# A change to a kernel

A Trainium2 kernel in raw Bass. Each change is traced through the code before it is run; then its result is given, and at the end why.

## The inputs

From the reference program:

~~~python
kernel_name = 'mk_hybrid_d1_jaxref_r8_ed8d17'
~~~

The reference program's inputs, by name, type and shape:

~~~text
L0_attn_a_hidden_states: float32 [2, 2048, 128]
L0_attn_a_Wq: float32 [1024, 128]
L0_attn_a_bq: float32 [1024]
L0_attn_a_Wk: float32 [1024, 128]
L0_attn_a_bk: float32 [1024]
L0_attn_a_Wv: float32 [1024, 128]
L0_attn_a_bv: float32 [1024]
L0_attn_a_Wo: float32 [128, 1024]
L0_attn_a_bo: float32 [128]
L0_attn_b_W: float32 [128, 384]
L0_ffn_w_router: float32 [128, 8]
L0_ffn_w1: float32 [8, 128, 512]
L0_ffn_b1: float32 [8, 512]
L0_ffn_w2: float32 [8, 512, 128]
L0_ffn_b2: float32 [8, 128]
~~~

## The kernel

This version passes the check below. Parts that the changes do not touch are left out, as marked.

~~~python
from contextlib import ExitStack
import concourse.bass as bass
from concourse import mybir
F32 = mybir.dt.float32
U32 = mybir.dt.uint32
I32 = mybir.dt.int32
F32R = mybir.dt.float32r
ALU = mybir.AluOpType
ACT = mybir.ActivationFunctionType
AX_X = mybir.AxisListType.X
P = 128
BATCH, SEQ, HID = 2, 2048, 128
TILES = BATCH * SEQ // P
SB_TILES = 4
SB = SB_TILES * P
NSB = TILES // SB_TILES
SB_PER_BATCH = NSB // BATCH
EPS = 1e-5
HEADS, HD = 16, 64
CHUNKS = HEADS * HD // P
QBUF = 4
NEG = -1e30
EXPERTS, FFN, TOPK = 8, 512, 2
STEP = 8
HCHUNKS = FFN // P
# ... lines 26 to 34 left out
MASKED = 2.0 ** 53
BTILES = SEQ // P
START = 1
class Memory:
    def __init__(self, nc, ctx):
        self.nc, self.ctx = nc, ctx
    def sb(self, name, shape, dt=F32):
        return self.ctx.enter_context(self.nc.sbuf_tensor(name, shape, dt))
    def psum(self, name, shape, dt=F32):
        return self.ctx.enter_context(self.nc.psum_tensor(name, shape, dt))
    def sem(self, name):
        return self.ctx.enter_context(self.nc.semaphore(name))
class Chain:
    def __init__(self, eng, sem):
        self.eng, self.sem, self.base, self.n = eng, sem, 0, 0
    def enter(self, start, i, per):
        self.base, self.n = start + i * per, 0
    def mark(self, ins):
        self.n += 1
        return ins.then_inc(self.sem, 1)
    def wait(self):
        self.eng.wait_ge(self.sem, START + self.base + self.n)
    def link(self, ins):
        self.mark(ins)
        self.wait()
def stand_alone(eng, s):
    eng.sem_inc(s.s_passed, 1)
NORM = "chain var std xn tp"
ROUTE = NORM + " xs xc lg sh ex both cnt slot total"
EXPERT = "t xT xl w1 w2 h gelu y yb yo"
SIGNALS = {
    "norm0": NORM + " xT high",
# ... lines 67 to 74 stand in the diff
    nc.gpsimd.memset(s.masks[:, :, :], 0.0).then_inc(s.s_mask, 1)
    pool.wait_ge(s.s_mask, 1)
    nc.gpsimd.affine_select(out=s.masks[:, :, 0:P], in_=s.masks[:, :, 0:P], compare_op=ALU.is_ge, fill=NEG,
                            base=0, pattern=[[0, SB_PER_BATCH], [1, P]], channel_multiplier=-1)
    nc.gpsimd.affine_select(out=s.masks[:, :, P:], in_=s.masks[:, :, P:], compare_op=ALU.is_ge, fill=NEG,
                            base=0, pattern=[[0, SB_PER_BATCH], [-1, P]], channel_multiplier=1).then_inc(s.s_mask, 1)
    pool.wait_ge(s.s_mask, 2)
    nc.gpsimd.tensor_copy(s.mask[:, :], s.masks[:, 1, :]).then_inc(s.s_mask, 1)
    pool.wait_ge(s.s_mask, 3)
    nc.gpsimd.memset(s.masks[:, 0, 0:P], NEG)
    nc.gpsimd.memset(s.K[:, :, :], 0.0)
    nc.gpsimd.memset(s.V[:, :, :, :, :], 1.0)
def fetch_outputs(sp, s, got):
    parts = s.yt.rearrange("(r t p) d -> r p t d", r=TOPK, p=P)
# ... lines 89 to 98 stand in the diff
    with ExitStack() as ctx:
        m = Memory(nc, ctx)
        stats = m.sb(f"stats{tag}", [P, TILES, 6])
        mean = m.sb(f"mean{tag}", [P, TILES])
        rstd = m.sb(f"rstd{tag}", [P, TILES])
        tmp = m.sb(f"tmp{tag}", [P, 6, TILES])
        tp = m.psum(f"tp{tag}", [P, 2, SB])
        S = s.signals[f"norm{tag}"]
        xn = m.sb(f"xn{tag}", [P, 2, SB_TILES, P])
        if collect:
            got = m.sb(f"got{tag}", [P, TOPK, TILES, P])
# ... lines 110 to 114 left out
        if collect:
            @block.sync
            def _(sp):
                fetch_outputs(sp, s, got)
        @block.vector
        def _(dve):
            ch = Chain(dve, S["chain"])
            def statistics(i):
# ... lines 123 to 139 left out
                nc.vector.tensor_scalar(tmp[:, 5, r], tmp[:, 4, r], EPS, None, ALU.add).then_inc(S["var"], 1)
            def normalise(i):
                r = tiles(i)
                dve.wait_ge(S["std"], START + i + 1)
                ch.link(nc.vector.reciprocal(rstd[:, r], tmp[:, 0, r]))
                if i >= 2:
                    dve.wait_ge(S["tp"], START + i - 1)
                for k in range(SB_TILES):
                    t = i * SB_TILES + k
                    ins = nc.vector.tensor_scalar(normalised(i)[:, k, :], s.x[:, t, :], mean[:, t:t + 1],
                                                  rstd[:, t:t + 1], ALU.subtract, ALU.mult)
                ins.then_inc(S["xn"], 1)
# ... lines 152 to 157 left out
        def _(act):
            if first:
                act.wait_ge(s.s_wqkvo, 64)
                for w, high in ((s.wq, s.wqh), (s.wk, s.wkh)):
                    nc.scalar.copy(high[:, :, :], w[:, :, :]).then_inc(S["high"], 1)
            for i in range(NSB + 1):
                if i < NSB:
                    act.wait_ge(S["var"], START + i + 1)
                    nc.scalar.activation(tmp[:, 0, tiles(i)], tmp[:, 5, tiles(i)], ACT.Sqrt).then_inc(S["std"], 1)
                if i > 0:
                    act.wait_ge(S["tp"], START + i)
                    nc.scalar.copy(s.xT[:, (i - 1) * SB:i * SB], tp[:, (i - 1) % 2, :]).then_inc(S["xT"], 1)
        @block.tensor
        def _(pe):
            pe.wait_ge(s.s_const, CONSTS)
            for i in range(NSB):
                pe.wait_ge(S["xn"], START + i + 1)
                if i >= 2:
                    pe.wait_ge(S["xT"], START + i - 1)
# ... lines 177 to 179 left out
        if first:
            @block.gpsimd
            def _(pool):
# ... lines 183 to 186 left out
class Router:
    LINKS = 30
    def __init__(self, nc, m, s, tag, bufs, primed, where=lambda g: g):
        self.nc, self.s, self.S, self.nth, self.bufs, self.primed = nc, s, s.signals[f"norm{tag}"], tag // 2, bufs, primed
        self.where = where
        small = [P, SB_TILES, EXPERTS]
        def sb(name, shape, dt=F32):
            return m.sb(f"r{tag}_{name}", shape, dt)
        self.put = [m.sem(f"r_put{tag}{k}") for k in range(bufs)]
        self.stats = sb("stats", [P, SB_TILES, 6])
        self.mean, self.rstd = (sb(n, [P, SB_TILES]) for n in ("mean", "rstd"))
        self.tmp = sb("tmp", [P, 6, SB_TILES])
        self.xs = sb("xs", [P, SB])
        self.xw = sb("xw", [P, bufs, TOPK, SB_TILES, ROW])
        self.sh, self.ex, self.pr, self.top, self.tf, self.both, self.place = (
            sb(n, small) for n in "sh ex pr top tf both place".split())
        self.ti = sb("ti", small, U32)
        self.red = sb("red", [P, 3, SB_TILES])
        self.hot, self.picked = (sb(n, [P, TOPK, SB_TILES, EXPERTS]) for n in ("hot", "picked"))
        self.acc = sb("acc", [P, SB_TILES + 1, EXPERTS])
        self.slotf = sb("slotf", [P, TOPK, SB_TILES])
        self.slot = sb("slot", [P, bufs, TOPK, SB_TILES], U32)
        self.few = sb("few", [P, 7, EXPERTS])
        self.fewi = sb("fewi", [P, 2, EXPERTS], I32)
    def buf(self, g):
        return g % self.bufs if isinstance(g, int) else 0
    def hold(self, eng, signal, value):
        eng.wait_ge(signal, value)
        if not isinstance(value, int):
            stand_alone(eng, self.s)
    def tile(self, g, t):
        return self.s.x[:, bass.ds(self.where(g) * SB_TILES + t, 1), :].rearrange("p o d -> p (o d)")
    def start(self, dve):
        self.ch = Chain(dve, self.S["chain"])
    def begin(self, dve, g):
        self.ch = Chain(dve, self.S["chain"])
        self.ch.enter(0, g, self.LINKS)
    def link(self, ins, alone=False):
        self.ch.link(ins)
        if alone and not isinstance(self.ch.base, int):
            stand_alone(self.ch.eng, self.s)
    def statistics(self, dve, g):
        nc, tmp, stats = self.nc, self.tmp, self.stats
# ... lines 230 to 238 left out
        self.link(nc.vector.scalar_tensor_tensor(tmp[:, 4, :], tmp[:, 2, :], 1.0 / HID, tmp[:, 3, :], ALU.mult, ALU.add))
        nc.vector.tensor_scalar(tmp[:, 5, :], tmp[:, 4, :], EPS, None, ALU.add).then_inc(self.S["var"], 1)
    def root(self, act, g):
        act.wait_ge(self.S["var"], START + g + 1)
        self.nc.scalar.activation(self.tmp[:, 0, :], self.tmp[:, 5, :], ACT.Sqrt).then_inc(self.S["std"], 1)
    def normalise(self, dve, g):
        self.hold(dve, self.S["std"], START + g + 1)
        self.link(self.nc.vector.reciprocal(self.rstd[:, :], self.tmp[:, 0, :]))
        if self.primed or g >= self.bufs:
            self.hold(dve, self.put[self.buf(g)],
                      16 * self.primed + 16 * TOPK * SB_TILES * (g // self.bufs if isinstance(g, int) else g))
        for t in range(SB_TILES):
            ins = self.nc.vector.tensor_scalar(
# ... lines 252 to 257 stand in the diff
            ins = self.nc.tensor.transpose(tp[:, t * P:(t + 1) * P], self.xw[:, self.buf(g), 0, t, 0:HID], self.s.ident[:, :])
        ins.then_inc(self.S["tp"], 1)
    def read(self, act, g, tp):
        act.wait_ge(self.S["tp"], START + g + 1)
        self.nc.scalar.copy(self.xs[:, :], tp).then_inc(self.S["xs"], 1)
    def logits(self, pe, g, lg):
        pe.wait_ge(self.S["xs"], START + g + 1)
        for t in range(SB_TILES):
            ins = self.nc.tensor.matmul(lg[:, t * EXPERTS:(t + 1) * EXPERTS], self.xs[:, t * P:(t + 1) * P],
                                        self.s.w_router[:, :], start=True, stop=True)
        ins.then_inc(self.S["lg"], 1)
    def shift(self, dve, g, lg):
        self.hold(dve, self.S["lg"], START + g + 1)
        logits = lg.rearrange("p (t e) -> p t e", e=EXPERTS)
        self.link(self.nc.vector.tensor_reduce(self.red[:, 0, :], logits, AX_X, ALU.max))
        self.nc.vector.tensor_tensor(self.sh[:, :, :], logits, self.red[:, 0, :].unsqueeze(2).to_broadcast(
            [P, SB_TILES, EXPERTS]), ALU.subtract).then_inc(self.S["sh"], 1)
    def exponentials(self, act, g):
        act.wait_ge(self.S["sh"], START + g + 1)
        self.nc.scalar.activation(self.ex[:, :, :], self.sh[:, :, :], ACT.Exp).then_inc(self.S["ex"], 1)
    def order(self, dve, g):
        nc, red, wide = self.nc, self.red, [P, SB_TILES, EXPERTS]
# ... lines 280 to 284 left out
        for t in range(SB_TILES):
            ins = nc.vector.max(self.top[:, t, :], self.pr[:, t, :])
        self.link(ins, alone=True)
    def choose(self, dve, g):
        nc, wide, copy = self.nc, [P, SB_TILES, EXPERTS], self.nc.vector.tensor_copy
        for t in range(SB_TILES):
            ins = nc.vector.max_index(self.ti[:, t, :], self.top[:, t, :], self.pr[:, t, :])
        self.ch.mark(ins)
        for k in range(TOPK):
            self.ch.mark(copy(self.xw[:, self.buf(g), k, :, HID + 1], self.top[:, :, k]))
        self.link(copy(self.xw[:, self.buf(g), :, :, HID].bitcast(U32), self.s.ids[:, :, bass.ts(self.where(g), SB_TILES)]))
        self.link(copy(self.tf[:, :, :], self.ti[:, :, :]))
        self.ch.mark(nc.vector.tensor_tensor(self.hot[:, 0, :, :], self.s.iota[:, :].unsqueeze(1).to_broadcast(wide),
                                             self.tf[:, :, 0:1].to_broadcast(wide), ALU.is_equal))
# ... lines 299 to 304 stand in the diff
        dve.sem_inc(self.S["both"], 1)
    def count(self, pe, g, cnt):
        pe.wait_ge(self.S["both"], START + g + 1)
        self.nc.tensor.matmul(cnt, self.s.before[:, :], self.both[:, :, :].rearrange("p t e -> p (t e)"),
                              start=True, stop=False)
        self.nc.tensor.matmul(cnt, self.s.ones[:, :], self.acc[:, 0:SB_TILES, :].rearrange("p t e -> p (t e)"),
                              start=False, stop=True).then_inc(self.S["cnt"], 1)
    def assign(self, dve, g, cnt):
        nc, wide = self.nc, [P, SB_TILES, EXPERTS]
        self.hold(dve, self.S["cnt"], START + g + 1)
        self.ch.mark(nc.vector.tensor_copy(self.acc[:, 0, :], self.acc[:, SB_TILES, :]))
        self.link(nc.vector.tensor_tensor(self.place[:, :, :], cnt.rearrange("p (t e) -> p t e", e=EXPERTS),
                                          self.s.base[:, :].unsqueeze(1).to_broadcast(wide), ALU.add))
    def slots(self, dve, g):
# ... lines 319 to 322 left out
        nc.vector.tensor_copy(self.slot[:, self.buf(g), :, :], self.slotf[:, :, :]).then_inc(self.S["slot"], 1)
        assert isinstance(g, int) or self.ch.n == self.LINKS, self.ch.n
    def nothing(self, pool):
        pool.wait_ge(self.s.s_zero, 1)
        self.nc.gpsimd.indirect_dma_start(
            out=self.s.yt, out_offset=bass.IndirectOffsetOnAxis(ap=self.s.zeros[:, HID:HID + 1].bitcast(U32), axis=0),
            in_=self.s.zeros[:, 0:HID], in_offset=None, bounds_check=TOPK * TILES * P - 1,
            oob_is_err=False).then_inc(self.put[0], 16)
    def second(self, pool, g):
        self.hold(pool, self.S["xn"], START + g + 1)
        rows = self.xw[:, self.buf(g), :, :, :]
        self.nc.gpsimd.tensor_copy(rows[:, 1, :, 0:HID], rows[:, 0, :, 0:HID]).then_inc(self.S["xc"], 1)
    def scatter(self, pool, g, tiles):
        rows = self.s.xg[self.nth].rearrange("j p d -> (j p) d")
        self.hold(pool, self.S["xc"], START + g + 1)
        self.hold(pool, self.S["slot"], START + g + 1)
        for t in tiles:
            for r in range(TOPK):
                self.nc.gpsimd.indirect_dma_start(
                    out=rows, out_offset=bass.IndirectOffsetOnAxis(ap=self.slot[:, self.buf(g), r, t:t + 1], axis=0),
                    in_=self.xw[:, self.buf(g), r, t, :], in_offset=None).then_inc(self.put[self.buf(g)], 16)
    def scattered(self, pool):
        for put in self.put:
            pool.wait_ge(put, 16 * self.primed + 16 * TOPK * TILES // self.bufs)
# ... lines 347 to 349 left out
    def table(self, dve, total, past, skip, emf):
        nc, s, few, fewi, copy = self.nc, self.s, self.few, self.fewi, self.nc.vector.tensor_copy
        ch = self.ch
# ... lines 353 to 374 left out
def tail_stage(nc, sems, s, rt):
    with ExitStack() as ctx:
# ... lines 377 to 381 left out
        cnt = m.psum("r_cnt", [P, SB])
        total = m.psum("r_total", [P, SB])
        S = rt.S
# ... lines 385 to 388 left out
        def _(sp):
            for to, of in s.late:
                sp.dma_start(to, of).then_inc(s.s_late, 16)
        @block.vector
        def _(dve):
# ... lines 394 to 408 left out
        def _(act):
# ... lines 410 to 413 left out
            for e in range(EXPERTS):
                nc.scalar.copy(s.w1h[:, e, :], s.w1[:, e, :]).then_inc(S["high"], 1)
        @block.tensor
        def _(pe):
# ... lines 418 to 422 left out
        def _(pool):
# ... lines 424 to 426 left out
def window_stage(nc, sems, s, rt):
    with ExitStack() as ctx:
# ... lines 429 to 432 left out
        K, V, masks, mask = s.K, s.V, s.masks, s.mask
# ... lines 434 to 437 left out
        ls, rs = (m.sb(n, [P, 2, SB_TILES, 2]) for n in ("ls", "rs"))
# ... lines 439 to 444 left out
        pt = m.psum("pt", [P, 2, 2, 2, P])
        po = m.psum("po", [P, 2, SB])
        pout = m.psum("pout", [P, SB_TILES, P])
        S = s.signals["window"]
# ... lines 449 to 453 left out
        ROOT, TURN, LOGITS, EXPS, COUNT = (2, 2), (3, 2), (3, 3), (4, 0), (5, 2)
        few = ps[:, 0, 2 * P:2 * P + SB_TILES * EXPERTS]
# ... lines 456 to 460 left out
        def _(pe):
# ... lines 462 to 585 left out
        def _(act):
            def probabilities(c, b, G):
                act.wait_ge(S["max"], START + 2 * G + 2)
                for h in range(2):
                    nc.scalar.activation(sc[:, b, h, :], sc[:, b, h, :], ACT.Exp, scale=-1.0,
                                         bias=mx[:, b, h:h + 1],
# ... lines 592 to 648 left out
        def _(dve):
# ... lines 650 to 676 left out
            def invert(u, c):
                dve.wait_ge(S["p"], START + 2 * SB_TILES * (u + 1))
                nc.vector.reciprocal(rs[:, c % 2, :, :], ls[:, c % 2, :, :]).then_inc(S["rs"], 1)
            def normalise(u, c):
                dve.wait_ge(S["pv"], START + SB_TILES * (u + 1))
                dve.wait_ge(S["out"], START + u + 1)
                dve.wait_ge(S["r_sb"], START + u + 1)
                nc.vector.tensor_tensor(oT[:, :], po[:, c % 2, :], rT[:, :], ALU.mult).then_inc(S["norm"], 1)
            def add_out(sb):
                dve.wait_ge(S["out"], START + CHUNKS * sb + 1)
                dve.wait_ge(S["xs"], START + sb + 1)
                own = s.padded[:, bass.ts(sb, SB_TILES), :]
# ... lines 689 to 754 left out
        def _(sp):
# ... lines 756 to 764 left out
        def _(pool):
# ... lines 766 to 777 left out
            def add_bias(sb):
                own = s.padded[:, bass.ts(sb + 1, SB_TILES), :]
# ... lines 780 to 840 left out
def expert_stage(nc, sems, tag, s):
    with ExitStack() as ctx:
# ... lines 843 to 853 left out
        py = m.psum(f"py{tag}", [P, 2, SB])
        S = s.signals[f"experts{tag}"]
        load, put, nth = s.load, s.put, tag // 2
        xg = s.xg[nth]
        block = ctx.enter_context(nc.Block())
        def steps(eng, body, ahead=None, behind=False):
# ... lines 860 to 877 left out
        def place(eng, j):
            return eng.value_load(s.gmap[0:1, bass.ds(j, 1)], min_val=0, max_val=XBLOCKS - 1)
        def rows(dram, j):
            return dram[bass.ds(j, 1), :, :].rearrange("o (p r) d -> p (o r) d", r=GROUP // P)
        @block.sync
        def _(sp):
            def fetch(g, k):
                sp.dma_start(xt[:, k, :, :], rows(xg, g)).then_inc(load[k], 16)
            def turn(jj):
                gs = [place(sp, STEP * jj + LEAD + a) if not outside(jj, a, LEAD) else None for a in range(STEP)]
                for k in range(STEP):
                    if not outside(jj, k, LEAD):
                        if not outside(jj, k, LEAD - STEP):
                            was = k + LEAD - STEP
                            sp.wait_ge(put[was % STEP], 32 * (nth * ROUNDS + jj + 1 + was // STEP))
# ... lines 893 to 897 left out
        def _(pool):
            def turn(jj):
                for k in range(STEP):
                    pool.wait_ge(S["yo"], START + STEP * jj + k + 1)
                    stand_alone(pool, s)
                    for r in range(GROUP // P):
                        nc.gpsimd.indirect_dma_start(
                            out=s.yt, out_offset=bass.IndirectOffsetOnAxis(ap=xt[:, k, r, HID:HID + 1].bitcast(U32), axis=0),
                            in_=yo[:, k % YBUF, r, :], in_offset=None, bounds_check=TOPK * TILES * P - 1,
                            oob_is_err=False).then_inc(put[k], 16)
            rounds(pool, turn)
            for k in range(STEP):
                pool.wait_ge(put[k], 32 * (nth + 1) * ROUNDS)
        @block.tensor
        def _(pe):
            def turn(j, k, use):
                pe.wait_ge(load[k % STEP], 16 * (nth * ROUNDS + use))
# ... lines 915 to 949 left out
        def _(act):
            def read(j, k):
                act.wait_ge(S["t"], START + j + 1)
                nc.scalar.copy(xh[:, k % 2, :], px[:, 0:GROUP]).then_inc(S["xT"], 1)
            def gelu(j, k, e):
                act.wait_ge(S["h"], START + j + 1)
                for i in range(HCHUNKS):
                    nc.scalar.activation(hT[:, k % 2, i, :], ph[:, k % 2, i, :], ACT.Gelu_apprx_tanh,
                                         bias=s.b1[:, bass.ds(e * HCHUNKS + i, 1)]).then_inc(S["gelu"], 1)
# ... lines 959 to 973 left out
        def _(dve):
# ... lines 975 to 977 left out
            def low_x(j, k):
                dve.wait_ge(S["xT"], START + j + 1)
                nc.vector.tensor_tensor(xl[:, k % 2, :], px[:, 0:GROUP], xh[:, k % 2, :].bitcast(F32),
                                        ALU.subtract).then_inc(S["xl"], 1)
            def second_weights(j, k, e):
                nc.vector.tensor_copy(w2s[:, k % 2, :, :], s.w2[:, e, :, :]).then_inc(S["w2"], 1)
            def keep(j, k, e):
                dve.wait_ge(S["y"], START + j + 1)
                nc.vector.tensor_tensor(yo[:, k % YBUF, :, :], py[:, k % 2, 0:GROUP].rearrange("p (r d) -> p r d", d=P),
                                        s.b2[:, bass.ds(e, 1), :].to_broadcast([P, GROUP // P, HID]),
                                        ALU.add).then_inc(S["yb"], 1)
# ... lines 989 to 993 left out
            def body(jj, k, es, e_before):
# ... lines 995 to 999 left out
                if not outside(jj, k, -1):
                    if not outside(jj, k, -1 - YBUF):
                        was = k - 1 - YBUF
                        dve.wait_ge(put[was % STEP], 32 * (nth * ROUNDS + jj + 1 + was // STEP))
# ... lines 1004 to 1009 left out
            first_weights(0, 0, e0)
            first_weights(1, 1, e1)
            low_x(0, 0)
            low_x(1, 1)
            second_weights(0, 0, e0)
            steps(dve, body, 2, behind=True)
            dve.wait_ge(put[(GROUPS - 1 - YBUF) % STEP], 32 * (nth * ROUNDS + (GROUPS - 1 - YBUF) // STEP + 1))
            keep(GROUPS - 1, GROUPS - 1, expert(dve, GROUPS - 1))
# ... lines 1018 to 1024 stand in the diff
        qT = m.sb("qT", [P, SEQ])
        kT = m.sb("kT", [P, SEQ])
        V = m.sb("bV", [P, BTILES, HID + 1])
        U = m.sb("U", [P, UBUF, SB])
        tri = m.sb("tri", [P, P])
        mn = m.sb("mn", [P, UBUF, BTILES // 4])
# ... lines 1031 to 1038 stand in the diff
        po = m.psum("bpo", [P, 2, SB])
        past, skip = (m.sb(x, [P, GROUPS, EXPERTS]) for x in ("bpast", "bskip"))
        emf = m.sb("bemf", [P, 3, GROUPS])
        S = s.signals["full"]
        block = ctx.enter_context(nc.Block())
        rows = [(BTILES - 1 - r, [(k, min(4, BTILES - k)) for k in range(BTILES - 1 - r, BTILES, 4)])
# ... lines 1045 to 1051 stand in the diff
            return [j for j in range(NSB) if ROUTE_AT[j] + step == now]
# ... lines 1053 to 1060 stand in the diff
        def _(pe):
            pe.wait_ge(s.s_late, 64)
            def route(b, g, now):
                for j in at(b, g, TURN):
                    rt.turn(pe, j, bank(now))
                for j in at(b, g, LOGITS):
                    rt.logits(pe, j, bank(now)[:, 0:few])
                for j in at(b, g, COUNT):
                    rt.count(pe, j, bank(now)[:, 0:few])
            def routed(b, g):
                for j in at(b, g - 1, TURN):
                    pe.wait_ge(rt.S["xs"], START + j + 1)
                for j in at(b, g - 1, LOGITS):
                    pe.wait_ge(rt.S["sh"], START + j + 1)
                for j in at(b, g - 1, COUNT):
                    pe.wait_ge(rt.S["slot"], START + j + 1)
            for b in range(BATCH):
                xs = s.xT[:, b * SEQ:(b + 1) * SEQ]
                def scores(g):
                    r, i, c, k0, n = chunk[g]
                    if g >= 2:
                        pe.wait_ge(S["copy"], START + NCH * b + g - 1)
                    nc.tensor.matmul(ps[:, g % 2, 0:n * P], qT[:, i * P:(i + 1) * P], kT[:, k0 * P:(k0 + n) * P],
                                     start=True, stop=True).then_inc(S["s"], 1)
                for a in range(16):
                    if a >= 2:
                        pe.wait_ge(S["qk"], START + 8 * b + min(a - 1, 8))
                    if 10 <= a < 14:
                        pe.wait_ge(S["v"], START + 4 * b + a - 9)
                    if a >= 14:
                        pe.wait_ge(S["pre"], START + 4 * b + a - 13)
                    if a < 2:
                        pe.wait_ge(S["pre"], START + 4 * b)
# ... lines 1094 to 1097 left out
                    sl = slice(a % 4 * SB, (a % 4 + 1) * SB)
# ... lines 1099 to 1110 left out
                    ins.then_inc(S["proj"], 1)
                def turn(g):
                    r, i, c, k0, n = chunk[g]
                    pe.wait_ge(S["p"], START + NCH * b + g + 1)
                    pe.wait_ge(S["pt"], START + NCH * b + max(g - 1, 0))
                    routed(b, g)
                    for t in range(n):
                        ins = nc.tensor.transpose(pt[:, g % 2, t, :], U[:, g % UBUF, t * P:(t + 1) * P], s.ident[:, :])
                    ins.then_inc(S["t"], 1)
                def values(g):
                    r, i, c, k0, n = chunk[g]
                    pe.wait_ge(S["pt"], START + NCH * b + g + 1)
                    if c == 0:
# ... lines 1124 to 1130 stand in the diff
                    if at(b, g, TURN) or at(b, g, LOGITS) or at(b, g, COUNT):
                        pe.wait_ge(S["pt"], START + NCH * b + g)
                        route(b, g, g)
                    if g + AHEAD < NCH:
                        scores(g + AHEAD)
                    if g > 0:
                        values(g - 1)
                values(NCH - 1)
            for now in range(NCH, NCH + MORE):
                g = now
                routed(1, g)
                if at(1, g, TURN) or at(1, g, LOGITS) or at(1, g, COUNT):
                    pe.wait_ge(S["pt"], START + END)
# ... lines 1144 to 1146 left out
        def _(act):
# ... lines 1148 to 1154 left out
            for b in range(BATCH):
                for a in range(8):
                    act.wait_ge(S["proj"], START + 16 * b + a + 1)
                    if a == 0:
                        act.wait_ge(S["pv"], START + NCH * b)
                    sl = slice(a % 4 * SB, (a % 4 + 1) * SB)
                    if a < 4:
                        ins = nc.scalar.copy(kT[:, sl], pp[:, a % 2, :])
                    else:
                        ins = nc.scalar.mul(qT[:, sl], pp[:, a % 2, :], float(HID) ** -0.5 / MASKED)
                    ins.then_inc(S["qk"], 1)
                def copy(g):
                    r, i, c, k0, n = chunk[g]
                    act.wait_ge(S["s"], START + NCH * b + g + 1)
                    if g >= UBUF:
                        act.wait_ge(S["t"], START + NCH * b + g - UBUF + 1)
                    nc.scalar.copy(U[:, g % UBUF, 0:n * P], ps[:, g % 2, 0:n * P]).then_inc(S["copy"], 1)
                def exponentials(g):
                    r, i, c, k0, n = chunk[g]
                    bias = st[:, r % UBUF, 1:2]
                    if c == 0:
                        act.wait_ge(S["bias"], START + BTILES * b + r + 1)
# ... lines 1177 to 1183 stand in the diff
                    if g >= 2:
                        act.wait_ge(S["pv"], START + NCH * b + g - 1)
                    nc.scalar.copy(pT[:, g % 2, 0:n, :], pt[:, g % 2, 0:n, :]).then_inc(S["pt"], 1)
                for g in range(AHEAD - 1):
                    copy(g)
                exponentials(0)
                for g in range(NCH):
                    if g + AHEAD - 1 < NCH:
                        copy(g + AHEAD - 1)
                    if g + 1 < NCH:
# ... lines 1194 to 1196 left out
            for g in range(NCH, NCH + MORE):
                route(1, g)
        @block.vector
        def _(dve):
            ch = Chain(dve, S["chain"])
            nc.vector.memset(V[:, :, HID:], 1.0)
            nc.vector.memset(pre[:, 0, :], 0.0)
            for i in range(1, BTILES):
                nc.vector.memset(pre[:, i, HID:], float(i * P))
            rt.start(dve)
# ... lines 1207 to 1226 stand in the diff
                    dve.wait_ge(S["proj"], START + 16 * b + a + 1)
                    if a == 8:
                        dve.wait_ge(S["pv"], START + NCH * b)
                    g = a % 4 * SB_TILES
                    nc.vector.tensor_copy(V[:, g:g + SB_TILES, 0:HID],
                                          pp[:, a % 2, :].rearrange("p (t d) -> p t d", t=SB_TILES)).then_inc(S["v"], 1)
                def sums(a):
                    dve.wait_ge(S["proj"], START + 16 * b + a + 1)
                    for t in range(SB_TILES):
                        i = a % 4 * SB_TILES + t
                        if i < BTILES - 1:
                            ins = nc.vector.tensor_tensor(pre[:, i + 1, 0:HID], pre[:, i, 0:HID],
                                                          pp[:, a % 2, t * P:(t + 1) * P], ALU.add)
                            ch.link(ins)
                    dve.sem_inc(S["pre"], 1)
                def take(g):
# ... lines 1243 to 1270 stand in the diff
                    sums(a)
                for g in range(NCH):
                    if g + AHEAD - 1 < NCH:
                        take(g + AHEAD - 1)
                    if g >= 2 and chunk[g - 2][0] != chunk[g - 1][0]:
                        finish(chunk[g - 2][0])
                    route(b, g)
                for r in range(chunk[NCH - 2][0], BTILES):
                    finish(r)
                assert ch.n == MARKS, ch.n
            for g in range(NCH, NCH + MORE):
                route(1, g)
            rt.table(dve, ps[:, 0, 0:EXPERTS], past, skip, emf)
        @block.gpsimd
        def _(pool):
            nc.gpsimd.memset(tri[:, :], 1.0).then_inc(S["tri"], 1)
            pool.wait_ge(S["tri"], START + 1)
            nc.gpsimd.affine_select(out=tri[:, :], in_=tri[:, :], compare_op=ALU.is_ge, fill=0.0, base=0,
# ... lines 1289 to 1315 stand in the diff
            rt.scattered(pool)
CONSTS = 2
class Shared:
    pass
def bass_hybrid(nc, hidden, wq, wk, wv, wo, bq, bk, bv, bo, wb, w_router, w1, b1, w2, b2, cos, sin, out):
    with ExitStack() as ctx:
        m = Memory(nc, ctx)
        s = Shared()
        s.padded = m.sb("x", [P, SB_TILES + TILES, HID])
        s.x = s.padded[:, SB_TILES:, :]
        s.xT = m.sb("xT", [P, TILES * P])
        s.ids = m.sb("ids", [P, TOPK, TILES], U32)
# ... lines 1328 to 1330 left out
        s.base = m.sb("base", [P, EXPERTS])
        s.before = m.sb("before", [P, P])
        s.xg = [nc.dram_tensor(f"xg{n}", [XBLOCKS, GROUP, ROW], F32, kind="Internal").ap() for n in range(2)]
        s.yt = nc.dram_tensor("yt", [TOPK * TILES * P, HID], F32, kind="Internal").ap()
# ... lines 1335 to 1337 left out
        s.wb = m.sb("wb", [P, 3 * HID])
        s.ident = m.sb("ident", [P, P])
        s.ones = m.sb("ones", [P, P])
        s.iota = m.sb("iota", [P, EXPERTS])
        s.bq, s.bk = (m.sb(n, [P, CHUNKS]) for n in ("bq", "bk"))
        s.s_x = [m.sem(f"s_x{i}") for i in range(NSB // 2)]
        s.s_const, s.s_small, s.s_wqkvo, s.s_rope, s.s_late, s_out = (
            m.sem(n) for n in "s_const s_small s_wqkvo s_rope s_late s_out".split())
# ... lines 1346 to 1352 stand in the diff
        s.s_zero, s.s_zeroed, s.s_zeroed2, s.s_count, s.s_mask = (
            m.sem(n) for n in ("s_zero", "s_zeroed", "s_zeroed2", "s_count", "s_mask"))
        rt = Router(nc, m, s, 1, 1, 1)
        with ExitStack() as actx:
            a = Memory(nc, actx)
            s.wv, s.wo = (a.sb(n, [P, CHUNKS, P]) for n in ("wv", "wo"))
            s.wqh, s.wql, s.wkh, s.wkl = (a.sb(n, [P, CHUNKS, P], F32R) for n in ("wqh", "wql", "wkh", "wkl"))
            s.lin, s.rot = (a.sb(n, [P, 2, SB]) for n in ("lin", "rot"))
            s.wq, s.wk = (x[:, :, :].rearrange("p a (b c) -> p (a b) c", c=P) for x in (s.lin, s.rot))
            s.K = a.sb("K", [P, CHUNKS, P + SB])
# ... lines 1363 to 1365 left out
            s.mask = a.sb("mask", [P, 2 * P])
# ... lines 1367 to 1371 left out
            with nc.Block() as block:
                @block.sync
                def _(sp):
                    for i in range(NSB):
                        r = slice(i * SB_TILES, (i + 1) * SB_TILES)
                        sp.dma_start(s.x[:, r, :], tokens[:, r, :]).then_inc(s.s_x[i // 2], 16)
                    for to, of in ((s.cos, cos), (s.sin, sin)):
                        sp.dma_start(to[:, :], of).then_inc(s.s_rope, 16)
                    sp.dma_start(s.bv[:, :, :], bv.unsqueeze(0).to_broadcast([P, CHUNKS, P])).then_inc(s.s_rope, 16)
                    sp.dma_start(s.bo[:, :], bo.unsqueeze(0).to_broadcast([P, HID])).then_inc(s.s_rope, 16)
                    sp.dma_start(s.wb[:, :], wb).then_inc(s.s_late, 16)
                    sp.dma_start(s.b2[:, :, :], b2.unsqueeze(0).to_broadcast([P, EXPERTS, HID])).then_inc(s.s_late, 16)
                @block.tensor
                def _(pe):
                    for of_stage in s.signals.values():
                        for signal in of_stage.values():
                            pe.sem_inc(signal, START)
                @block.scalar
                def _(act):
                    for to, of in ((s.wq, wq), (s.wk, wk), (s.wv, wv), (s.wo, wo)):
                        act.dma_start(to[:, :, :], of).then_inc(s.s_wqkvo, 16)
                    for to, of in small:
                        act.dma_start(to[:, :], of).then_inc(s.s_small, 16)
                @block.gpsimd
                def _(pool):
                    nc.gpsimd.memset(s.ident[:, :], 0.0).then_inc(s.s_const, 1)
# ... lines 1398 to 1402 left out
                    nc.gpsimd.iota(number[:, :], pattern=[[1, GROUPS]], base=0, channel_multiplier=0).then_inc(s.s_count, 1)
                    pool.wait_ge(s.s_count, 2)
                    nc.gpsimd.affine_select(out=s.before[:, :], in_=s.before[:, :], compare_op=ALU.is_gt, fill=0.0,
                                            base=0, pattern=[[1, P]], channel_multiplier=-1)
# ... lines 1407 to 1411 left out
                def _(dve):
# ... lines 1413 to 1433 left out
def last_stage(nc, sems, s, out, s_out):
    with ExitStack() as ctx:
        m = Memory(nc, ctx)
        got = m.sb("got", [P, TOPK, TILES, P])
        S = s.signals["last"]
# ... lines 1439 to 1441 left out
        def _(dve):
            ch = Chain(dve, S["chain"])
            for i in range(NSB):
                combine(nc, ch, s, got, i, 2)
                dve.sem_inc(S["sum"], 1)
        @block.sync
        def _(sp):
            fetch_outputs(sp, s, got)
            for i in range(NSB):
                sp.wait_ge(S["sum"], START + i + 1)
                r = slice(i * SB_TILES, (i + 1) * SB_TILES)
                sp.dma_start(tokens[:, r, :], s.x[:, r, :]).then_inc(s_out, 16)
            sp.wait_ge(s_out, 16 * NSB)
def kernel(**inputs):
# ... lines 1456 to 1462 left out
    rows = (_np.arange(CHUNKS)[:, None] * P + feature[None, :]).reshape(-1)
# ... lines 1464 to 1486 left out
~~~

## The check

Each version is built for the chip and then run in the instruction-level simulator with its race detector on. The run must end, and the outputs must be finite and agree with the reference within bounds. A version can fail by a data race, a semaphore race, a deadlock, NaN or inf, wrong values, a read of memory that it has not written, or a refusal by the build. The simulator fills memory that was never written with NaN and refuses most reads of bytes that still belong to an earlier tile.

## Change 1, to the kernel above

~~~diff
--- before.py
+++ after.py
@@ -67,8 +67,8 @@
     "window": "xs xh xl q_ps k_ps v_ps q_sb k_sb v_sb q_sh k_sh q_cos k_cos q_rdy k_rdy "
               "k_prev v_prev s max p t pt pv rs rb r r_sb norm out res chain pool",
     "norm1": ROUTE + " high", "experts1": EXPERT,
-    "norm2": NORM + " xT", "full": "proj qk v s copy u bias p w0 t pt pv pre flag o chain tri",
-    "norm3": ROUTE, "experts3": EXPERT,
+    "norm2": NORM + " xT", "full": "proj qk v s copy u bias p w0 t pt pv pre diag least o chain tri",
+    "norm3": ROUTE + " rs ti pc", "experts3": EXPERT,
     "last": "chain sum",
 }
 def window_constants(nc, pool, s):
@@ -89,10 +89,10 @@
     for i in range(NSB):
         r = slice(i * SB_TILES, (i + 1) * SB_TILES)
         for k in range(TOPK):
-            sp.dma_start(got[:, k, r, :], parts[k][:, r, :]).then_inc(s.fetched[i], 16)
+            sp.dma_start(got[:, k, r, :], parts[k][:, r, :]).then_inc(s.fetched[i // 2], 16)
 def combine(nc, ch, s, got, i, nth):
     r = slice(i * SB_TILES, (i + 1) * SB_TILES)
-    ch.eng.wait_ge(s.fetched[i], 16 * TOPK * nth)
+    ch.eng.wait_ge(s.fetched[i // 2], 32 * TOPK * nth)
     for k in range(TOPK):
         ch.link(nc.vector.tensor_tensor(s.x[:, r, :], s.x[:, r, :], got[:, k, r, :], ALU.add))
 def norm_stage(nc, sems, tag, s, first=False, collect=False):
@@ -252,6 +252,17 @@
                 self.xw[:, self.buf(g), 0, t, 0:HID], self.tile(g, t),
                 self.mean[:, t:t + 1], self.rstd[:, t:t + 1], ALU.subtract, ALU.mult)
         ins.then_inc(self.S["xn"], 1)
+    def invert(self, dve, g):
+        self.hold(dve, self.S["std"], START + g + 1)
+        self.nc.vector.reciprocal(self.rstd[:, :], self.tmp[:, 0, :]).then_inc(self.S["rs"], 1)
+    def normalise_on_pool(self, pool, g):
+        pool.wait_ge(self.S["rs"], START + g + 1)
+        if g >= self.bufs:
+            pool.wait_ge(self.put[self.buf(g)], 16 * TOPK * SB_TILES * (g // self.bufs))
+        for t in range(SB_TILES):
+            ins = self.nc.gpsimd.tensor_scalar(self.xw[:, self.buf(g), 0, t, 0:HID], self.tile(g, t),
+                                               self.mean[:, t:t + 1], self.rstd[:, t:t + 1], ALU.subtract, ALU.mult)
+        ins.then_inc(self.S["xn"], 1)
     def turn(self, pe, g, tp):
         pe.wait_ge(self.S["xn"], START + g + 1)
         for t in range(SB_TILES):
@@ -299,6 +310,34 @@
         self.link(nc.vector.tensor_tensor(self.hot[:, 1, :, :], self.s.iota[:, :].unsqueeze(1).to_broadcast(wide),
                                           self.tf[:, :, 1:2].to_broadcast(wide), ALU.is_equal))
         self.link(nc.vector.tensor_tensor(self.both[:, :, :], self.hot[:, 0, :, :], self.hot[:, 1, :, :], ALU.add))
+    def locate(self, dve, g):
+        for t in range(SB_TILES):
+            ins = self.nc.vector.max_index(self.ti[:, t, :], self.top[:, t, :], self.pr[:, t, :])
+        ins.then_inc(self.S["ti"], 1)
+    def choose_on_pool(self, pool, g):
+        nc, wide, copy = self.nc, [P, SB_TILES, EXPERTS], self.nc.gpsimd.tensor_copy
+        ch, rows = self.pool_chain, self.xw[:, self.buf(g), :, :, :]
+        pool.wait_ge(self.S["ti"], START + g + 1)
+        for k in range(TOPK):
+            ch.mark(copy(rows[:, k, :, HID + 1], self.top[:, :, k]))
+        ch.mark(copy(rows[:, :, :, HID].bitcast(U32), self.s.ids[:, :, bass.ts(self.where(g), SB_TILES)]))
+        ch.link(copy(self.tf[:, :, :], self.ti[:, :, :]))
+        if g > 0:
+            pool.wait_ge(self.S["slot"], START + g)
+        for k in range(TOPK):
+            ch.mark(nc.gpsimd.tensor_tensor(self.hot[:, k, :, :], self.s.iota[:, :].unsqueeze(1).to_broadcast(wide),
+                                            self.tf[:, :, k:k + 1].to_broadcast(wide), ALU.is_equal))
+        if g > 0:
+            ch.mark(copy(self.acc[:, 0, :], self.acc[:, SB_TILES, :]))
+        ch.wait()
+        ch.link(nc.gpsimd.tensor_tensor(self.both[:, :, :], self.hot[:, 0, :, :], self.hot[:, 1, :, :], ALU.add))
+        for t in range(SB_TILES):
+            ch.link(nc.gpsimd.tensor_tensor(self.acc[:, t + 1, :], self.acc[:, t, :], self.both[:, t, :], ALU.add))
+        pool.sem_inc(self.S["both"], 1)
+    def place_of(self, dve, g, cnt):
+        self.hold(dve, self.S["cnt"], START + g + 1)
+        self.link(self.nc.vector.tensor_tensor(self.place[:, :, :], cnt.rearrange("p (t e) -> p t e", e=EXPERTS),
+                                               self.s.base[:, :].unsqueeze(1).to_broadcast([P, SB_TILES, EXPERTS]), ALU.add))
     def accumulate(self, dve, g):
         for t in range(SB_TILES):
             self.link(self.nc.vector.tensor_tensor(self.acc[:, t + 1, :], self.acc[:, t, :], self.both[:, t, :], ALU.add))
@@ -1018,7 +1057,7 @@
 def full_stage(nc, sems, s):
     AHEAD = 7
     UBUF = AHEAD + 3
-    FBUF = 3
+    DBUF = 3
     with ExitStack() as ctx:
         m = Memory(nc, ctx)
         rt = Router(nc, m, s, 3, 2, 0, lambda j: BTILES // SB_TILES * (j // 4) + 3 - j % 4)
@@ -1031,8 +1070,7 @@
         st = m.sb("st", [P, UBUF, 4])
         pT = m.sb("bpT", [P, 2, 4, P])
         pre = m.sb("pre", [P, BTILES, HID + 1])
-        flag = m.sb("flag", [P, FBUF, SB])
-        oo = m.sb("oo", [P, 2, HID + 1])
+        diag = m.sb("diag", [P, DBUF, P])
         pp = m.psum("pp", [P, 2, SB])
         ps = m.psum("bps", [P, 2, SB])
         pt = m.psum("bpt", [P, 2, 4, P])
@@ -1045,7 +1083,7 @@
                 for r in range(BTILES)]
         first = [sum(len(chunks) for _, chunks in rows[:r]) for r in range(BTILES + 1)]
         NCH = first[-1]
-        MARKS = 2 * BTILES + BTILES - 1 + sum(len(chunks) > 1 for _, chunks in rows)
+        MARKS = 3 * BTILES - 1
         chunk = [(r, i, c, k0, n) for r, (i, chunks) in enumerate(rows) for c, (k0, n) in enumerate(chunks)]
         def at(b, g, step):
             now = NCH * b + g
@@ -1053,8 +1091,10 @@
         ROUTE_AT = [first[4 * j % BTILES + 4] + 1 + NCH * (j // 4) for j in range(NSB)]
         ROUTE_AT[3], ROUTE_AT[4], ROUTE_AT[5], ROUTE_AT[7] = NCH + 3, NCH + 10, NCH + 17, 2 * NCH + 1
         END, MORE = 2 * NCH, 12
-        STATS, ROOT, NORMALISE, TURN, LOGITS, EXPS, CHOOSE, SUM, COUNT, SLOTS, SCATTER = 0, 0, 1, 2, 3, 3, 4, 5, 6, 6, 7
+        STATS, ROOT, NORMALISE, TURN, LOGITS, EXPS, CHOOSE, SUM, COUNT, SLOTS, SCATTER = 0, 0, 1, 2, 3, 3, 4, 4, 6, 6, 7
         few = SB_TILES * EXPERTS
+        ONE = sum(len(chunks) == 1 for _, chunks in rows)
+        MORE_THAN_ONE = BTILES - ONE
         def bank(g):
             return pt[:, (g - 1) % 2, :, :].rearrange("p a b -> p (a b)")
         @block.tensor
@@ -1124,7 +1164,12 @@
                         pe.wait_ge(S["o"], START + BTILES * b + max(r - 1, 0))
                     for t in range(n):
                         ins = nc.tensor.matmul(po[:, r % 2, 0:HID + 1], pT[:, g % 2, t, :], V[:, k0 + t, :],
-                                               start=(c == 0 and t == 0), stop=(k0 + t == BTILES - 1))
+                                               start=(c == 0 and t == 0), stop=False)
+                    if c == len(rows[r][1]) - 1:
+                        pe.wait_ge(S["pre"], START + 4 * (b + 1))
+                        pe.wait_ge(S["diag"], START + BTILES * b + r + 1)
+                        ins = nc.tensor.matmul(po[:, r % 2, 0:HID + 1], diag[:, r % DBUF, :], pre[:, i, :],
+                                               start=False, stop=True)
                     ins.then_inc(S["pv"], 1)
                 for g in range(NCH):
                     turn(g)
@@ -1177,7 +1222,7 @@
                         nc.scalar.activation(st[:, r % UBUF, 2:3], s.ones[:, 0:1], ACT.Exp, scale=-MASKED,
                                              bias=bias).then_inc(S["w0"], 1)
                     sl = U[:, g % UBUF, 0:n * P]
-                    nc.scalar.activation(sl, sl, ACT.Exp, scale=MASKED, bias=bias).then_inc(S["p"], 1)
+                    nc.scalar.activation(sl, sl, ACT.Exp, scale=-MASKED, bias=bias).then_inc(S["p"], 1)
                 def read(g):
                     n = chunk[g][4]
                     act.wait_ge(S["t"], START + NCH * b + g + 1)
@@ -1207,20 +1252,18 @@
             rt.link(nc.vector.memset(rt.acc[:, 0, :], 0.0))
             def route(b, g):
                 for j in at(b, g, SLOTS):
-                    rt.assign(dve, j, bank(g)[:, 0:few])
+                    rt.place_of(dve, j, bank(g)[:, 0:few])
                     rt.slots(dve, j)
                 for j in at(b, g, LOGITS):
                     rt.shift(dve, j, bank(g)[:, 0:few])
                 for j in at(b, g, CHOOSE):
                     rt.order(dve, j)
-                    rt.choose(dve, j)
-                for j in at(b, g, SUM):
-                    rt.accumulate(dve, j)
+                    rt.locate(dve, j)
                 for j in at(b, g, STATS):
-                    ch.wait()
+                    dve.wait_ge(S["o"], START + 4 * (j + 1))
                     rt.statistics(dve, j)
                 for j in at(b, g, NORMALISE):
-                    rt.normalise(dve, j)
+                    rt.invert(dve, j)
             for b in range(BATCH):
                 ch.enter(0, b, MARKS)
                 for a in range(8, 12):
@@ -1243,28 +1286,29 @@
                     r, i, c, k0, n = chunk[g]
                     if c == 0 and r >= UBUF:
                         dve.wait_ge(S["p"], START + NCH * b + first[r - UBUF + 1])
-                    dve.wait_ge(S["flag"], START + NCH * b + g + 1)
+                    dve.wait_ge(S["copy"], START + NCH * b + g + 1)
+                    if c == 0:
+                        dve.wait_ge(S["tri"], START + 2 + BTILES * b + r + 1)
                     to = U[:, g % UBUF, 0:n * P]
-                    top = mn[:, r % UBUF, c:c + 1]
-                    nc.vector.tensor_tensor_reduce(to, to, flag[:, g % FBUF, 0:n * P], 1.0, -3e38, ALU.subtract, ALU.max,
-                                                   top).then_inc(S["u"], 1)
-                    if c == len(rows[r][1]) - 1:
-                        dve.wait_ge(S["u"], START + NCH * b + g + 1)
+                    nc.vector.scalar_tensor_tensor(to, to, 0.0, to, ALU.is_equal, ALU.subtract).then_inc(S["u"], 1)
+                    dve.wait_ge(S["u"], START + NCH * b + g + 1)
+                    last = c == len(rows[r][1]) - 1
+                    least = mn[:, r % UBUF, c:c + 1]
+                    ins = nc.vector.tensor_reduce(least, to, AX_X, ALU.min)
+                    if last:
+                        ch.link(ins)
                         if c > 0:
-                            top = st[:, r % UBUF, 0:1]
-                            ch.link(nc.vector.tensor_reduce(top, mn[:, r % UBUF, 0:c + 1], AX_X, ALU.max))
-                        nc.vector.tensor_scalar(st[:, r % UBUF, 1:2], top, -MASKED, None, ALU.mult).then_inc(S["bias"], 1)
+                            least = st[:, r % UBUF, 0:1]
+                            nc.vector.tensor_reduce(least, mn[:, r % UBUF, 0:c + 1], AX_X, ALU.min).then_inc(S["least"], 1)
+                            dve.wait_ge(S["least"], START + MORE_THAN_ONE * b + r - ONE + 1)
+                        nc.vector.tensor_scalar(st[:, r % UBUF, 1:2], least, MASKED, None, ALU.mult).then_inc(S["bias"], 1)
                 def finish(r):
                     i = rows[r][0]
                     dve.wait_ge(S["pv"], START + NCH * b + first[r + 1])
-                    dve.wait_ge(S["w0"], START + BTILES * b + r + 1)
-                    nc.vector.scalar_tensor_tensor(oo[:, r % 2, :], pre[:, i, :], st[:, r % UBUF, 2:3],
-                                                   po[:, r % 2, 0:HID + 1], ALU.mult, ALU.add).then_inc(S["o"], 1)
-                    dve.wait_ge(S["o"], START + BTILES * b + r + 1)
-                    ch.link(nc.vector.reciprocal(st[:, r % UBUF, 3:4], oo[:, r % 2, HID:]))
+                    ch.link(nc.vector.reciprocal(st[:, r % UBUF, 3:4], po[:, r % 2, HID:HID + 1]))
                     own = s.x[:, b * BTILES + i, :]
-                    ch.mark(nc.vector.scalar_tensor_tensor(own, oo[:, r % 2, 0:HID], st[:, r % UBUF, 3:4], own,
-                                                           ALU.mult, ALU.add))
+                    nc.vector.scalar_tensor_tensor(own, po[:, r % 2, 0:HID], st[:, r % UBUF, 3:4], own,
+                                                   ALU.mult, ALU.add).then_inc(S["o"], 1)
                 for g in range(AHEAD - 1):
                     take(g)
                 for a in range(12, 16):
@@ -1289,27 +1333,39 @@
                                     pattern=[[1, P]], channel_multiplier=-1).then_inc(S["tri"], 1)
             pool.wait_ge(S["tri"], START + 2)
             pool.wait_ge(s.s_zeroed2, 16 * ZERO_DMAS)
+            rt.pool_chain = Chain(pool, rt.S["pc"])
             def route(b, g):
+                for j in at(b, g, NORMALISE):
+                    rt.normalise_on_pool(pool, j)
+                    rt.second(pool, j)
+                for j in at(b, g, SUM):
+                    rt.choose_on_pool(pool, j)
                 for t in range(SB_TILES):
                     for j in at(b, g, SCATTER + t):
                         rt.scatter(pool, j, (t,))
-                for j in at(b, g, TURN):
-                    rt.second(pool, j)
             for b in range(BATCH):
-                def mark(g):
+                def mask(g):
                     r, i, c, k0, n = chunk[g]
-                    pool.wait_ge(S["copy"], START + NCH * b + g + 1)
-                    of = U[:, g % UBUF, 0:n * P]
                     if c == 0:
-                        nc.gpsimd.tensor_tensor(of[:, 0:P], of[:, 0:P], tri[:, :], ALU.mult).then_inc(S["tri"], 1)
-                        pool.wait_ge(S["tri"], START + 2 + BTILES * b + r + 1)
-                    pool.wait_ge(S["u"], START + NCH * b + max(g + 1 - FBUF, 0))
-                    nc.gpsimd.tensor_scalar(flag[:, g % FBUF, 0:n * P], of, 0.0, None, ALU.is_equal).then_inc(S["flag"], 1)
+                        pool.wait_ge(S["copy"], START + NCH * b + g + 1)
+                        of = U[:, g % UBUF, 0:P]
+                        nc.gpsimd.tensor_tensor(of, of, tri[:, :], ALU.mult).then_inc(S["tri"], 1)
+                def weigh(g):
+                    r, i, c, k0, n = chunk[g]
+                    if c == 0:
+                        pool.wait_ge(S["w0"], START + BTILES * b + r + 1)
+                        if BTILES * b + r >= DBUF:
+                            pool.wait_ge(S["o"], START + BTILES * b + r - DBUF + 1)
+                        nc.gpsimd.tensor_scalar(diag[:, r % DBUF, :], s.ident[:, :], st[:, r % UBUF, 2:3], None,
+                                                ALU.mult).then_inc(S["diag"], 1)
                 for g in range(AHEAD - 1):
-                    mark(g)
+                    mask(g)
+                weigh(0)
                 for g in range(NCH):
                     if g + AHEAD - 1 < NCH:
-                        mark(g + AHEAD - 1)
+                        mask(g + AHEAD - 1)
+                    if g + 1 < NCH:
+                        weigh(g + 1)
                     route(b, g)
             for g in range(NCH, NCH + MORE):
                 route(1, g)
@@ -1346,7 +1402,7 @@
         s.s_passed = m.sem("s_passed")
         s.load = [m.sem(f"e_load{k}") for k in range(STEP)]
         s.put = [m.sem(f"e_put{k}") for k in range(STEP)]
-        s.fetched = [m.sem(f"got{i}") for i in range(NSB)]
+        s.fetched = [m.sem(f"got{i}") for i in range(NSB // 2)]
         s.signals = {stage: {n: m.sem(f"{stage}_{n}") for n in names.split()} for stage, names in SIGNALS.items()}
         small = [(s.bq, bq), (s.bk, bk), (s.b1, b1), (s.w_router, w_router)]
         s.n_small = len(small)
~~~

### Trace

1. Hunks in order.
 - SIGNALS: "full" drops `flag` and gains `diag least`; "norm3" gains `rs ti pc`.
 - Fetch/combine: `s.fetched[i // 2]`, target `32 * TOPK * nth`.
 - Router: new `invert`, `normalise_on_pool`, `locate`, `choose_on_pool`, `place_of`.
 - full_stage buffers: `flag` and `oo` leave, `diag` [P,3,128] arrives. `MARKS`, `SUM` and `ONE` change.
 - PE `values`: an added diag matmul ends each row's group in po.
 - ACT: the exp scale changes sign.
 - DVE `route`, `take`, `finish` are rewritten.
 - Pool: `mark` becomes `mask`; `weigh` is added; `route` gains Router work.
 - Fetched semaphores drop from 8 to 4.

2. Fetch counts. With TILES=32 and NSB=8, each pair of i issues 2*TOPK=4 DMAs, so 64 per collection. `32 * TOPK * nth` is 64, then 128. The wait is for the full total, so no partial mixture of the two i's can meet it. Semaphores: minus 4 fetched, minus flag, plus diag, least, rs, ti, pc, which nets to zero.

3. Sign algebra. Old U held `x - (x==0)`, with a max and bias -MASKED*max. The new line `scalar_tensor_tensor(to, to, 0.0, to, ALU.is_equal, ALU.subtract)` gives `(x==0) - x`, the negation. The min is minus the old max; `least*MASKED` is the same bias; `scale=-MASKED` restores the exponent. The w0 line is unchanged and still gets the same bias. Values agree.

4. Row geometry. Row r has r+1 tiles and ceil((r+1)/4) chunks: rows 0-3 one, 4-7 two, 8-11 three, 12-15 four. NCH=40, ONE=4. `least` is waited at START+12b+r-3: r=4 gives 1, r=15 gives 12, and b=1 r=4 gives 13. Marks per batch: 16 links in `take`, 16 in `finish`, 15 in `sums`, making 47 = `3 * BTILES - 1`. The assert holds.

5. Does `take` read unfinished data? It waits `copy` for g+1 and, at c==0, tri START+2+16b+r+1. Pool emits two tri increments first, then one per row in `mask`, which itself waits `copy`. Then the `u` wait precedes `tensor_reduce`. Earlier chunks' reduces carry no mark, but the last one's `ch.link` follows them on VectorE, whose queue is strict FIFO in the Trainium skill (PSUM page); the single-column read of `least` comes after that wait. A same-engine read after write needs the semaphore (VectorE page), and here it has one.

6. U reuse and ACT. `exponentials` at c==0 waits `bias`, produced after all takes of that row. ACT `copy(g)` waits `t` for g-10, so mask, take and exp of the old chunk are past. Row state in mn and st column 1 keeps its `p` wait.

7. st column 2 now has a Pool reader. Can ACT overwrite it at row r while Pool reads row r-10? Pool's `diag` increment leads to the PE wait, then `pv`, then DVE `finish(r-10)`. For r=10, first[10]=18, so its first take is at loop 12, its last (chunk 20) at loop 14; row 0 finished at loop 2. For r=15 (chunks 36-39), the last take is at loop 33, while row 5 finished at loop 9. ACT waits the later bias. In batch 1, all rows of batch 0 are finished first. Ordered.

8. diag slots. Row r uses r%3; Pool waits `o` for row r-3. At the batch boundary, b=1 r=0 uses slot 0, last used by b=0 r=15, yet the count is only START+14. Does this race? `weigh` first waits w0 for b=1 r=0, which needs its bias, which DVE issues after `finish(15)` of batch 0, which waited the final `pv`. The PE read is complete. Slots 1 and 2 last held rows 13 and 14; also covered.

9. The new matmul. `diag` is ident scaled per partition by w0, so `diag.T @ pre[:, i, :]` gives w0[p]*pre[p,:], the old product; all F32, 129 columns, one bank po[r%2]. The group's first matmul alone has start=True, and each buffer is its own 2 KiB bank. PE waits `pre` at START+4(b+1), all four `sums`, issued before the DVE loop. Column HID of pre is set at stage start. Can batch 1 `sums` overwrite pre under the read? They come after `finish(15)`, which waited `pv`.

10. finish. Reciprocal on po is linked, then `scalar_tensor_tensor` has one PSUM tensor (po), one SBUF tensor, one pointer scalar: legal. `o` fires on that instruction, so PE's `o` wait for r-2 still frees the bank.

11. Does the stats wait block its own engine? `S["o"]` is needed at START+4(j+1). j=0: ROUTE_AT=5, finish(3) runs at loop 5 before `route`. j=1: 13, finish(7). j=2: 25, finish(11). j=3: 43, batch 0 all done. j=4 at 50: needs 20, finish(3) of b=1 ran at 45. j=7 at 81: after all. It closes.

12. Cycles through Pool. At loop g: mask(g+6) needs scores(g+6), issued by PE in loop g-1. weigh(g+1) needs w0 from ACT loop g and `finish(r-3)`, whose last chunk is at most g-2, so DVE loop g; DVE's take(g+6) there needs mask(g+6), already issued. That finish needs PE values(g-2), in PE loop g-1. PE at loop g waits diag for a row ending at g-1, weighed at Pool loop g-2 or sooner. Route: rs at step 1 and ti at step 4 come from the same DVE loop index, after its take; PE needs xn at step 2 and `both` at step 6, both from earlier loops. `weigh(0)` precedes the loop and needs ACT's `exponentials(0)`. No cycle in printed lines.

13. Router on Pool. `mean` and `rstd` are complete before `rs`; the next j's statistics come after DVE has waited lg(j), downstream of xn(j). xw slot g%2: `put` at 16*8*(g//2), all scatters into that buffer so far; j=5 waits 256 on put[1] at step 58, with j=3's scatters issued by 53.
 `choose_on_pool` waits `ti`; top precedes it by the link in `order`. `pc` waits count every mark. hot, both and acc are overwritten only after `slot` of g-1, which follows `cnt`. acc[0] at g=0 was zeroed on DVE, ordered by `ti`. Only Pool raises `both` here. Scatter waits `slot`, downstream of the pc waits on columns HID and HID+1.

14. Operands. All Pool operands are SBUF; ids are U32 to U32, indices small. The Trainium skill does not list is_equal in a two-tensor Pool op or forbid it; the old code used is_equal on Pool with a scalar.

15. The carry of acc. `assign` copied acc[SB_TILES] to acc[0] after every j, the last included; now the copy happens only before j>0, so after j=7 acc[0] lags. Does the total read acc[0] or acc[SB_TILES]? The lines issuing the total matmul (1144-1146) and the table (353-374) are left out; printed lines do not show a reader of acc[0] afterwards. `count` reads acc[0:SB_TILES], correct for its own j.

16. Weighing. No printed fault is found. The riskiest new access is diag slot 0 at the batch boundary, closed by `pool.wait_ge(S["w0"], START + BTILES * b + r + 1)`. The remaining risk is the unseen reader of the final acc row, which would give wrong values, then a Pool operand rule. The forecast is that it passes.

Verdict before the run: it passes the check (chance of passing: 78 in 100).

### Result

The version was refused by the build.

~~~text
AssertionError: tensor_tensor on nc.gpsimd: is_equal with in0 dt.float32, in1 dt.float32 and out dt.float32 has no Pool-engine datapath: with a floating-point out the Pool engine runs only pow, or add, subtract and mult on floating-point inputs (neuron-cc: NCC_IBIR766 "the Pool engine only supports pow/add/subtract/mult for float TensorTensor", or NCC_IXCG966 / NCC_IXCG083 when in0 is a 32- or 64-bit integer); use nc.vector.tensor_tensor
  line 1328, in full_stage: @block.gpsimd
  line 1369, in _: route(b, g)
  line 1342, in route: rt.choose_on_pool(pool, j)
[cut]
~~~

## Trying a fix

The build refuses a Pool `tensor_tensor` with `is_equal`, float32 inputs and float32 output; the message allows only pow, add, subtract and mult there. It names lines 1328, 1369 and 1342, the last being `rt.choose_on_pool(pool, j)`, and is cut after that. In that method the added line `ch.mark(nc.gpsimd.tensor_tensor(self.hot[:, k, :, :], ...` compares `iota` with the broadcast index `tf`. A repair has to form the same one-hot rows on Pool through an accepted form. The earlier `mark` used Pool `tensor_scalar` with `is_equal`, and `tf[:, t, k:k+1]` holds one value per partition, so one such instruction per choice and tile does it. Moving the comparison back to VectorE would undo the intended move. The other printed Pool `tensor_tensor` calls use add or mult.

~~~diff
--- before.py
+++ after.py
@@ -316,5 +316,5 @@
         ins.then_inc(self.S["ti"], 1)
     def choose_on_pool(self, pool, g):
-        nc, wide, copy = self.nc, [P, SB_TILES, EXPERTS], self.nc.gpsimd.tensor_copy
+        nc, copy = self.nc, self.nc.gpsimd.tensor_copy
         ch, rows = self.pool_chain, self.xw[:, self.buf(g), :, :, :]
         pool.wait_ge(self.S["ti"], START + g + 1)
@@ -326,6 +326,7 @@
             pool.wait_ge(self.S["slot"], START + g)
         for k in range(TOPK):
-            ch.mark(nc.gpsimd.tensor_tensor(self.hot[:, k, :, :], self.s.iota[:, :].unsqueeze(1).to_broadcast(wide),
-                                            self.tf[:, :, k:k + 1].to_broadcast(wide), ALU.is_equal))
+            for t in range(SB_TILES):
+                ch.mark(nc.gpsimd.tensor_scalar(self.hot[:, k, t, :], self.s.iota[:, :], self.tf[:, t, k:k + 1], None,
+                                                ALU.is_equal))
         if g > 0:
             ch.mark(copy(self.acc[:, 0, :], self.acc[:, SB_TILES, :]))
~~~

Eight `tensor_scalar` instructions replace two refused ones and fill the same `hot` elements. Each is marked, so `ch.wait()` counts all eight before `both` is formed; `tf` is already linked and no buffer or semaphore is added. The pointer scalar matches the form in `normalise_on_pool`. The refusal may have hidden a second fault: a left-out total matmul could read `acc[:, 0, :]`, which now lags after the last group. That risk keeps the chance moderate. Chance of passing: 74 in 100.

The patched version passed the check.

The run confirms that the build accepts a Pool `tensor_scalar` with `is_equal` and a per-partition scalar in F32, and that the values stay right; it was not run on a chip. The patch cures the fault for the check and keeps the one-hot work on Pool. It gives up only the two wide instructions per group, now eight small ones. The forecast's total matmul reading `acc[:, 0, :]` was a guess at left-out lines; the run showed no fault there.

## Why change 1 failed

The deciding rule is the build's own: which operations Pool accepts depends on the instruction form and on the dtypes together, and the form with two tensor inputs takes no compare when its output is floating-point. The rule comes from the message. `iota`, `tf` and `hot` carry no dtype argument where they are allocated, so F32 is their default. Before the change the same comparisons stood in `choose` on `nc.vector`.

On a chip. The build refuses this version, so no program exists and nothing reaches a chip.

The trace in hindsight. Step 14 went wrong in what it drew from its last clause: "the old code used is_equal on Pool with a scalar." The clause is true and the step reached the deciding instruction, but it rested on a different instruction form. The `tensor_scalar` precedent was evidence for the form that the repair uses, not for `tensor_tensor`.

The printed code gave a warning. The two-tensor `is_equal` stood only on `nc.vector`, in `choose`, while the old Pool `tensor_tensor` in `mark` used `ALU.mult`. Step 16 named "a Pool operand rule" only as the last of its risks. Its "No printed fault is found" and its forecast of a pass were wrong, since the refused line is printed in the change.

The carry of `acc` raised in steps 15 and 16 was no fault in the check: the patched version leaves `acc[:, 0, :]` behind after the last group just as the change did, and it passed. Steps 8 and 11, on the `diag` slots and the `o` wait, hold.

To carry over. When a change moves an instruction from VectorE to the Pool engine, check the exact triple of instruction form, ALU operation and dtypes; a `tensor_scalar` compare on Pool does not show that a float `tensor_tensor` compare is accepted there.
